# A change to a kernel

A Trainium2 kernel in raw Bass. Each change is traced through the code before it is run; then its result is given, and at the end why.

## The inputs

From the reference program:

~~~python
kernel_name = 'mk_flamingo_gated_d1_seqx_r4_f37d0c'
~~~

The reference program's inputs, by name, type and shape:

~~~text
x: float32 [32, 128, 256]
ctx_1024: float32 [32, 128, 256]
g_xattn: float32 [1]
g_ffn: float32 [1]
L0_xattn_w_q: float32 [256, 256]
L0_xattn_b_q: float32 [256]
L0_xattn_w_k: float32 [256, 256]
L0_xattn_b_k: float32 [256]
L0_xattn_w_v: float32 [256, 256]
L0_xattn_b_v: float32 [256]
L0_xattn_w_o: float32 [256, 256]
L0_xattn_b_o: float32 [256]
L0_ffn_W1: float32 [8, 256, 1024]
L0_ffn_b1: float32 [8, 1024]
L0_ffn_W2: float32 [8, 1024, 256]
L0_ffn_b2: float32 [8, 256]
L0_ffn_Wr: float32 [256, 8]
L0_ffn_br: float32 [8]
~~~

## The kernel

This version passes the check below. Parts that the changes do not touch are left out, as marked.

~~~python
import concourse.bass as bass
from concourse import mybir
from contextlib import ExitStack
F32 = mybir.dt.float32
F16 = mybir.dt.float16
BF16 = mybir.dt.bfloat16
I32 = mybir.dt.int32
ALU = mybir.AluOpType
ACT = mybir.ActivationFunctionType
AX = mybir.AxisListType.X
P = 128
B, S, D = 32, 128, 256
T = B * S
HEADS, DK = 16, 16
KC = D // P
H = 1024
HC = H // P
E = 8
GT = 2
NG = B // GT
PAIRS = HEADS // 2
VA = DK + 1
WIDE = 6
MANY = 8
PRODUCTS = ((0, 0), (0, 1), (1, 0), (0, 2), (2, 0), (1, 1))
STACK = len(PRODUCTS) * DK
QUADS = 4 * GT
EPS = 1e-5
MASKED = 1e30
SPAN = 4
STEP = 2.0 ** 31
FUTURE = 2.0 ** 28
TILE = 2 * P
REG = T + TILE
ROW = D + E + 8
MAIN_TILES = (2 * T + E * (TILE - 1)) // TILE
ALL_TILES = E * T // TILE
EARLY = 4
RING = 8
X_SCALE = 1024.0
OFF_BIG = 1.0e6
def padding(eng, env, experts):
    eng.wait_ge(env["pad_rows_ready"], 1)
    for e in experts:
        place = eng.value_load(env["padplace"][0:1, e:e + 1], min_val=0, max_val=E * REG)
        eng.dma_start(env["xs_dram"][bass.ds(place, TILE), :].rearrange("(h p) r -> p h r", h=2),
                      env["padrow"][:, :].unsqueeze(1).to_broadcast([P, 2, ROW])).then_inc(env["pads_in"], 16)
def load_weights(sp, wts, w_dram, e, done):
    for layer in range(2):
        sp.dma_start(wts[:, e, 4096 * layer:4096 * (layer + 1)], w_dram[e, layer]).then_inc(done, 16)
class Links:
    def __init__(self, eng, sem):
        self.eng, self.sem, self.k = eng, sem, 0
    def __call__(self, ins):
        self.k += 1
        ins.then_inc(self.sem, 1)
        self.eng.wait_ge(self.sem, self.k)
    def later(self, ins):
        self.k += 1
        ins.then_inc(self.sem, 1)
    def wait(self):
        self.eng.wait_ge(self.sem, self.k)
    def restart(self):
        if self.k:
            self.eng.sem_clear(self.sem)
        self.k = 0
def there(g):
    return 0 <= g < NG if isinstance(g, int) else True
def bass_flamingo(nc, x, ctx_in, g_xattn, g_ffn, w_q, b_q, w_k, b_k, w_v, b_v, w_o, b_o,
                  W1, b1, W2, b2, Wr, br, out):
    xs_dram = nc.dram_tensor("token_rows", [E * REG + TILE, ROW], F32, kind="Internal").ap()
    w_dram = nc.dram_tensor("split_weights", [E, 2, P, 2 * 2048], F16, kind="Internal").ap()
    with ExitStack() as stack:
        def sb(name, shape, dt=F32):
            return stack.enter_context(nc.sbuf_tensor(name, shape, dt))
        def sem(name):
            return stack.enter_context(nc.semaphore(name))
        wts = sb("wts", [P, E, 4 * 2048], F16)
# ... lines 79 to 88 left out
        ident = sb("ident", [P, P])
# ... lines 90 to 106 left out
        all_slots = sb("all_slots", [P, B, 8], I32)
        b1t = sb("b1t", [P, E, HC])
        gscale, hscale, yscale = sb("gscale", [P, E]), sb("hscale", [P, E]), sb("yscale", [P, E])
# ... lines 110 to 114 left out
        mostint = sb("mostint", [1, 1], I32)
        tile_no = sb("tile_no", [1, MAIN_TILES])
# ... lines 117 to 119 left out
        tile_expert, tile_row = sb("tile_expert", [1, ALL_TILES], I32), sb("tile_row", [1, ALL_TILES], I32)
        numbers_made, pad_rows_ready, table_ready = sem("numbers_made"), sem("pad_rows_ready"), sem("table_ready")
        b1_sums, b1_total, most_ready, most_total = sem("b1_sums"), sem("b1_total"), sem("most_ready"), sem("most_total")
        scales_ready, weights_in, pads_in = sem("scales_ready"), sem("weights_in"), sem("pads_in")
        rows_placed, ties_in, row_in = sem("rows_placed"), sem("ties_in"), [sem(f"row_in{i}") for i in range(RING)]
        first_xs = [sb(f"xs{i}", [P, 2, ROW]) for i in range(2)]
        bank = [stack.enter_context(nc.psum_tensor(f"bank{i}", [P, 512], F32)) for i in range(8)]
        MOSTS, B1SUM = bank[3][0:1, 0:P], bank[4][:, 0:E]
        env = dict(locals())
        attention_and_routing(nc, env)
        experts(nc, env)
def attention_and_routing(nc, env):
# ... lines 132 to 134 left out
     b1t, stage, split, all_slots, wts, tile_no_int, numbers_made, weights_in) = (env[k] for k in (
         "x", "ctx_in", "g_xattn", "g_ffn", "w_q", "b_q", "w_k", "b_k", "w_v", "b_v", "w_o", "b_o",
         "W1", "b1", "W2", "Wr", "br", "out", "xs_dram", "w_dram", "bank", "qst", "kst", "qfull", "kfull", "ident",
         "negident", "qsteps", "ksteps", "earlier", "ones16", "rank1", "rank0", "ones8", "region0",
         "base", "mostsel", "tgx", "tgf", "gates_in", "power", "wscale", "wsquares", "padrow",
         "b1t", "stage", "split", "all_slots", "wts", "tile_no_int", "numbers_made", "weights_in"))
    with ExitStack() as stack:
        def sb(name, shape, dt=F32):
            return stack.enter_context(nc.sbuf_tensor(name, shape, dt))
        def sem(name):
            return stack.enter_context(nc.semaphore(name))
# ... lines 146 to 156 left out
        q_rest, k_rest = (sb(name, [P, 2, GT * P]) for name in ("q_rest", "k_rest"))
        va = [sb(f"va{i}", [P, GT, HEADS, VA]) for i in range(2)]
        rowmax = [sb(f"rowmax{i}", [P, 4], BF16) for i in range(2)]
        cover = [env["first_xs"][i // 2][:, :, :].rearrange("p h r -> p (h r)")[:, 256 * (i % 2):256 * (i % 2) + 256]
                 .bitcast(BF16).rearrange("p (a k) -> p a k", a=4) for i in range(4)]
        probs = [sb(f"probs{i}", [P, 4, P]) for i in range(4)]
        rden = sb("rden", [P, HEADS])
        ao = [sb(f"ao{i}", [P, HEADS, DK]) for i in range(2)]
        aoT = [sb(f"aoT{i}", [P, KC, P]) for i in range(2)]
        x2 = [sb(f"x2_{i}", [P, GT, D]) for i in range(2)]
        pay = [sb(f"pay{i}", [P, GT, ROW]) for i in range(2)]
        x2T = sb("x2T", [P, KC, GT * P])
        bn, bn1 = sb("bn", [P, GT, 6]), sb("bn1", [P, GT, 6])
        mv1, mv2 = sb("mv1", [P, GT, 2]), sb("mv2", [P, GT, 2])
        rs1, rs2 = sb("rs1", [P, GT]), sb("rs2", [P, GT])
# ... lines 172 to 182 left out
        BT = bank[0]
        PJA, PJB = bank[1], bank[2]
        SB = [bank[3], bank[4]]
        TB = [bank[5], bank[6]]
        OB = bank[7]
        ALLSUM = PJA[:, GT * MANY * E:GT * MANY * E + 4]
# ... lines 189 to 194 left out
        scattered = [[sem(f"scattered{b}_{i}") for i in range(2)] for b in range(GT)]
        var1_ready, rstd1_ready, xn_ready = sem("var1_ready"), sem("rstd1_ready"), sem("xn_ready")
        cT_psum, cT_ready = sem("cT_psum"), sem("cT_ready")
        xT_psum, xT_ready = sem("xT_psum"), sem("xT_ready")
# ... lines 199 to 207 left out
        o_psum, x2_ready = sem("o_psum"), sem("x2_ready")
        xb_ready = sem("xb_ready")
        var2_ready, rstd2_ready, xn2_ready = sem("var2_ready"), sem("rstd2_ready"), sem("xn2_ready")
        x2T_psum, x2T_ready = sem("x2T_psum"), sem("x2T_ready")
        r_psum, logits_read, shifted_ready = sem("r_psum"), sem("logits_read"), sem("shifted_ready")
        ex_ready, pos_psum, pos_read = sem("ex_ready"), sem("pos_psum"), sem("pos_read")
        slots_ready = sem("slots_ready")
# ... lines 215 to 234 left out
        def free_bt(pe, g, k):
            w = bt_before(g, k)
            if w:
                pe.wait_ge(*w)
        def loop_over_groups(eng, it):
            turn = 2 * EARLY
            def written_out(lo, hi):
                for g in range(lo, hi):
                    it(g, g % 2, g // 2, g < turn, g - 1 < turn)
# ... lines 244 to 252 left out
        def half_of(e, layer, part, stays, c):
            if stays:
                at = 4096 * layer + 2048 * part
                return wts[:, bass.ds(e, 1), at + c.start:at + c.stop].rearrange("p a n -> p (a n)")
            return split[layer][:, part, c]
        def arrived(eng, sems, g, par, dmas=1, ok=True):
            if ok:
                eng.wait_ge(sems[par], (g - par) * (8 * dmas) + 16 * dmas)
        def settled(eng):
            eng.sem_inc(waits_taken, 1)
        def when(eng, ok, s, value):
            if ok:
                eng.wait_ge(s, value)
        with nc.Block() as block:
            @block.sync
            def _(sp):
                def load(dst, src, done=params):
                    sp.dma_start(dst, src).then_inc(done, 16)
                def group_rows(a, g):
                    return a[bass.ds(g * (GT * P), GT * P), :].rearrange("(b p) d -> p b d", p=P)
# ... lines 273 to 352 left out
                sp.wait_ge(env["pads_in"], 16 * E)
                sp.wait_ge(env["rows_placed"], 1)
                for j in range(2):
                    row = sp.value_load(env["tile_row"][0:1, j:j + 1], min_val=0, max_val=E * REG)
                    sp.dma_start(env["first_xs"][j][:, :, :],
                                 xs_dram[bass.ds(row, TILE), :].rearrange("(h p) r -> p h r", h=2)
                                 ).then_inc(env["row_in"][j], 16)
            @block.gpsimd
            def _(pool):
                step = Links(pool, pool_steps)
# ... lines 363 to 395 left out
                def it(g, par, half, stays, stayed):
                    for n in range(QUADS):
                        if n in (1, 5) and there(g - 1):
                            b = n // 4
                            pool.wait_ge(var2_ready, (g - 1) * GT + b + 1)
                            pool.tensor_tensor(rs2[:, b:b + 1], mv2[:, b, 1:2], power[:, 0:1],
                                               ALU.pow).then_inc(rstd2_ready, 1)
                        if n == 2 and there(g):
                            arrived(pool, x_loaded, g, par)
                            when(pool, there(g - 2), x2_ready, (g - 1) * GT)
                            pool.wait_ge(bias_ready, 1)
                            pool.tensor_tensor(xb[par][:, :, :], xin[par][:, :, :],
                                               bo_all[:, :].unsqueeze(1).to_broadcast([P, GT, D]),
                                               ALU.add).then_inc(xb_ready, 1)
                        if there(g):
                            pool.wait_ge(max_ready, g * QUADS + n + 1)
                            settled(pool)
                            when(pool, n >= 4 or there(g - 1), st_psum, g * QUADS + n - 3)
                            settled(pool)
                            pool.affine_select(out=cover[n % 4][:, :, :],
                                               in_=rowmax[n % 2][:, :].unsqueeze(2).to_broadcast([P, 4, P]),
                                               compare_op=ALU.is_ge, fill=MASKED, base=0, pattern=[[0, 4], [-1, P]],
                                               channel_multiplier=1).then_inc(cover_ready, 1)
                        if n in (3, 4, 6, 7) and there(g - 2):
                            b, r = divmod((3, 4, 6, 7).index(n), 2)
                            if n == 3:
                                pool.wait_ge(slots_ready, g - 1)
                                settled(pool)
                            pool.indirect_dma_start(
                                out=xs_dram[:, :],
                                out_offset=bass.IndirectOffsetOnAxis(ap=slots[par][:, b, r:r + 1], axis=0),
                                in_=pay[par][:, b, :], in_offset=None,
                                bounds_check=E * REG - 1, oob_is_err=False).then_inc(scattered[b][par], 16)
                        if n == 7 and there(g + 2):
                            pool.wait_ge(var1_ready, g + 3)
                            when(pool, there(g + 1), xn_ready, g + 2)
                            pool.tensor_tensor(rs1[:, :], mv1[:, :, 1], power[:, 0:GT],
                                               ALU.pow).then_inc(rstd1_ready, 1)
# ... lines 434 to 458 left out
            def _(act):
                def first_part(g, g1, par, n):
                    w, dst, ps, psum, done, restacked = (
                        (1, keys, k_psum, PJB, k_first, kst_ready) if n == 1 else
                        (0, queries, q_psum, PJA, q_first, qst_ready))
                    act.wait_ge(ps, g1 + 1)
                    arrived(act, restacked, g, par, 6, there(g))
                    for odd in range(2):
                        last = act.activation(dst[:, 0, odd, :], psum[:, 256 * odd:256 * odd + 256],
                                              ACT.Identity, bias=bqk[:, w, odd:odd + 1])
                    last.then_inc(done, 1)
                def it(g, par, half, stays, stayed):
                    g1, p1 = g + 1, 1 - par
                    for n in range(QUADS):
# ... lines 473 to 508 left out
                        if n in (2, 6) and there(g - 1):
                            b = n // 4
                            act.wait_ge(x2T_psum, (g - 1) * GT + b + 1)
                            when(act, there(g - 2), r_psum, g - 1)
                            act.activation(x2T[:, :, b * P:(b + 1) * P],
                                           BT[:, 0:D].rearrange("p (k t) -> p k t", k=KC),
                                           ACT.Copy).then_inc(x2T_ready, 1)
                        if (n == 3 and there(g - 1)) or (n == 7 and there(g)):
                            b, tg = (1, g - 1) if n == 3 else (0, g)
                            act.wait_ge(aoT_psum, tg * GT + b + 1)
# ... lines 519 to 540 left out
            def _(dve):
# ... lines 542 to 551 left out
                step.later(dve.tensor_copy(base[:, :], ints[:, 2, :]))
                dve.tensor_scalar(negident[:, :], ident[:, :], -1.0, None, ALU.mult).then_inc(dve_consts, 1)
                step.wait()
                def variance(src, bn_, mv, done):
                    step(dve.bn_stats(bn_, src))
                    step(dve.bn_aggr(mv, bn_))
                    dve.tensor_scalar_add(mv[:, 1:2], mv[:, 1:2], EPS).then_inc(done, 1)
                def rest(g1, n):
                    w, dst, left, psum, first, done = ((1, keys, k_rest, PJB, k_first, k_left) if n == 1 else
                                                       (0, queries, q_rest, PJA, q_first, q_left))
                    dve.wait_ge(first, g1 + 1)
                    when(dve, there(g1 - 1), queries_ready if w == 0 else keys_ready, g1)
                    for odd in range(2):
                        last = dve.scalar_tensor_tensor(
                            out=left[:, odd, :], in0=psum[:, 256 * odd:256 * odd + 256],
                            scalar=bqk[:, w, odd:odd + 1], in1=dst[:, 0, odd, :], op0=ALU.add, op1=ALU.subtract)
                    last.then_inc(done, 1)
                def third(g1, p1, n):
                    dst, left, second, done, restacked = (
                        (keys, k_rest, k_second, keys_ready, kst_ready) if n == 2 else
                        (queries, q_rest, q_second, queries_ready, qst_ready))
                    dve.wait_ge(second, g1 + 1)
                    arrived(dve, restacked, g1 - 1, 1 - p1, 6, there(g1 - 1))
                    dve.tensor_tensor(dst[:, 2, :, :], left[:, :, :], dst[:, 1, :, :], ALU.subtract).then_inc(done, 1)
                def normalise(g, b):
                    t = g * GT + b
                    dve.wait_ge(pv_psum, (t + 1) * 4)
                    when(dve, there(g - 1), aoT_psum, t - 1)
                    o = OB[:, 0:HEADS * VA].rearrange("p (h v) -> p h v", h=HEADS)
                    step(dve.reciprocal(rden[:, :], o[:, :, DK]))
                    dve.tensor_tensor(ao[b][:, :, :], o[:, :, 0:DK],
                                      rden[:, :].unsqueeze(2).to_broadcast([P, HEADS, DK]),
                                      ALU.mult).then_inc(ao_ready, 1)
                def residual(g, b, psum, i):
                    t = g * GT + b
                    dve.wait_ge(o_psum, t + 1)
                    dve.wait_ge(xb_ready, g + 1)
                    arrived(dve, x2_stored, g - 2, i, 1, there(g - 2))
                    dve.scalar_tensor_tensor(out=x2[i][:, b, :], in0=psum[:, 0:D], scalar=tgx[:, 0:1],
                                             in1=xb[i][:, b, :], op0=ALU.mult, op1=ALU.add).then_inc(x2_ready, 1)
                    dve.wait_ge(x2_ready, t + 1)
                    variance(x2[i][:, b, :], bn[:, b, :], mv2[:, b, :], var2_ready)
                def norm2(g, b, i):
                    dve.wait_ge(rstd2_ready, g * GT + b + 1)
                    arrived(dve, scattered[b], g - 2, i, 2, there(g - 2))
                    dve.tensor_scalar(pay[i][:, b, 0:D], x2[i][:, b, :], mv2[:, b, 0:1], rs2[:, b:b + 1],
                                      ALU.subtract, ALU.mult).then_inc(xn2_ready, 1)
                def over_ranks(a):
                    return a.unsqueeze(2).to_broadcast([P, GT, 8, E])
# ... lines 601 to 739 left out
            def _(pe):
                pe.wait_ge(dve_consts, 1)
                def transposes(parts, done):
                    for i, (src, n) in enumerate(parts):
                        last = pe.transpose(BT[:, i * P:(i + 1) * P], src, ident[:, :])
                    last.then_inc(done, 1)
                def product(psum, lhsT, rhs):
                    for k in range(KC):
                        last = pe.matmul(psum, lhsT(k), rhs(k), start=k == 0, stop=k == KC - 1)
                    return last
                def it(g, par, half, stays, stayed):
                    g1, p1 = g + 1, 1 - par
                    for n in range(QUADS):
# ... lines 753 to 859 left out
                        if n in (2, 6) and there(g - 1):
                            b = n // 4
                            pe.wait_ge(xn2_ready, (g - 1) * GT + b + 1)
                            free_bt(pe, g, 2 if n == 2 else 4)
                            transposes([(pay[p1][:, b, k * P:(k + 1) * P], 0) for k in range(KC)], x2T_psum)
                        if (n == 3 and there(g - 1)) or (n == 7 and there(g)):
                            b, tg = (1, g - 1) if n == 3 else (0, g)
                            pe.wait_ge(ao_ready, tg * GT + b + 1)
# ... lines 868 to 884 left out
    small, tile_no = env["small"], env["tile_no"][:, 0:n]
    past, te, ts = env["past"][:, 0:n, :], env["te"][:, 0:n], env["ts"][:, 0:n]
    tile_expert, tile_row = env["tile_expert"][:, lo:hi], env["tile_row"][:, lo:hi]
    def by_tile(a):
        return a.unsqueeze(1).to_broadcast([1, n, E])
# ... lines 890 to 899 left out
def tile_table(dve, step, env):
# ... lines 901 to 938 left out
    step(dve.tensor_scalar(small[:, 1, :].bitcast(I32), wscale[:, 1, :].bitcast(I32), -1.0, 254 * one,
                           ALU.mult, ALU.add))
    dve.tensor_tensor(yscale[:, :], small[:, 0, :], small[:, 1, :], ALU.mult).then_inc(scales_ready, 1)
def experts(nc, env):
    (out, b2, xs_dram, w_dram, bank, wts, ident, region0, base, mostsel, wscale, wsquares, padrow,
     b1t, all_slots, gscale, hscale, yscale, mostint, tile_no, tile_expert, tile_row, weights_in, first_xs) = (
         env[k] for k in (
             "out", "b2", "xs_dram", "w_dram", "bank", "wts", "ident", "region0", "base", "mostsel",
             "wscale", "wsquares", "padrow", "b1t", "all_slots", "gscale", "hscale", "yscale",
             "mostint", "tile_no", "tile_expert", "tile_row", "weights_in", "first_xs"))
    with ExitStack() as stack:
        def sb(name, shape, dt=F32):
            return stack.enter_context(nc.sbuf_tensor(name, shape, dt))
        def sem(name):
            return stack.enter_context(nc.semaphore(name))
        b2_all = sb("b2_all", [P, E, D])
        xs = first_xs + [sb(f"xs{i}", [P, 2, ROW]) for i in range(2, RING)]
        xh = [sb(f"xh{i}", [P, 2, KC, TILE], F16) for i in range(2)]
        hf = sb("hf", [P, HC, TILE])
        hh = [sb(f"hh{i}", [P, 2, HC, TILE], F16) for i in range(2)]
        yb = [sb(f"yb{i}", [P, 2, D]) for i in range(2)]
        yg = [sb(f"yg{i}", [P, 2, D]) for i in range(2)]
        XT = bank[0]
        HB = bank[1:5]
        YB = [bank[5], bank[6]]
        b2_in = sem("b2_in")
        row_in = env["row_in"]
        added = [sem(f"added{i}") for i in range(2)]
        xT_psum, xhi_ready, xlo_ready = sem("xT_psum"), sem("xhi_ready"), sem("xlo_ready")
        h_psum, gelu_ready, split_ready = sem("h_psum"), sem("gelu_ready"), sem("split_ready")
        y_psum, yb_ready, yg_ready = sem("y_psum"), sem("yb_ready"), sem("yg_ready")
        rest_ready = sem("rest_ready")
        dve_steps, pool_steps, waits_taken = sem("dve_steps"), sem("pool_steps"), sem("waits_taken")
        def settled(eng):
            eng.sem_inc(waits_taken, 1)
        def pipeline(eng, it, lo, hi):
            def peeled(a, b):
                for i in range(a, b):
                    it(i, i % RING, lambda k, i=i: lo <= i + k < hi)
            first = -(-(lo + 1) // RING) * RING if hi > MAIN_TILES else hi
            rounds = (hi - 3 - first) // RING if hi > MAIN_TILES else 0
            peeled(lo - 2, first)
            if rounds:
                with eng.Fori(0, rounds) as u:
                    for m in range(RING):
                        it(u * RING + (first + m), m, lambda k: True)
            peeled(first + RING * rounds, hi)
        def all_tiles(eng, it):
            pipeline(eng, it, 0, MAIN_TILES)
            ties = eng.value_load(mostint[0:1, 0:1], min_val=0, max_val=E)
            with eng.If(ties > 2):
                eng.wait_ge(rest_ready, 1)
                pipeline(eng, it, MAIN_TILES, ALL_TILES)
        def when(eng, ok, s, value):
            if ok:
                eng.wait_ge(s, value)
        def before(i, n):
            return i >= n if isinstance(i, int) else True
        def expert_of(eng, i):
            return eng.value_load(tile_expert[0:1, bass.ds(i, 1)], min_val=0, max_val=E - 1)
        def added_value(i):
            return i * 16 + 16
        with nc.Block() as block:
            @block.sync
            def _(sp):
                def it(i, m, there):
                    if there(2) and not (isinstance(i, int) and i < 0):
                        j = i + 2
                        when(sp, before(j, RING), added[1], added_value(j - RING))
                        settled(sp)
                        row = sp.value_load(tile_row[0:1, bass.ds(j, 1)], min_val=0, max_val=E * REG)
                        sp.dma_start(xs[(m + 2) % RING][:, :, :],
                                     xs_dram[bass.ds(row, TILE), :].rearrange("(h p) r -> p h r", h=2)
                                     ).then_inc(row_in[(m + 2) % RING], 16)
                    if isinstance(i, int) and i == -1:
                        sp.dma_start(b2_all[:, :, :].rearrange("p e d -> p (e d)"), b2.partition_broadcast(P)).then_inc(b2_in, 16)
                    if isinstance(i, int) and -1 <= i <= 1:
                        for e in {-1: (EARLY,), 0: (EARLY + 1,), 1: range(EARLY + 2, E)}[i]:
                            sp.wait_ge(weights_in, 16 * 2 * e)
                            load_weights(sp, wts, w_dram, e, weights_in)
                all_tiles(sp, it)
                sp.wait_ge(weights_in, 16 * 2 * E)
                sp.wait_ge(b2_in, 16)
            @block.gpsimd
            def _(pool):
                def it(i, m, there):
                    if there(0):
                        for half in range(2):
                            pool.wait_ge(yg_ready, i * 2 + half + 1)
                            when(pool, half == 1 or before(i, 1), added[1 - half],
                                 added_value(i if half == 1 else i - 1))
                            settled(pool)
                            numbers = xs[m][:, half, D + E:D + E + 1].bitcast(I32)
                            pool.indirect_dma_start(
                                out=out[:, :], out_offset=bass.IndirectOffsetOnAxis(ap=numbers, axis=0),
                                in_=yg[m % 2][:, half, :], in_offset=None, compute_op=ALU.add
                                ).then_inc(added[half], 16)
                def last(tiles):
                    for half in range(2):
                        pool.wait_ge(added[half], added_value(tiles - 1))
                pipeline(pool, it, 0, MAIN_TILES)
                last(MAIN_TILES)
                ties = pool.value_load(mostint[0:1, 0:1], min_val=0, max_val=E)
                with pool.If(ties > 2):
                    pipeline(pool, it, MAIN_TILES, ALL_TILES)
                    last(ALL_TILES)
            @block.scalar
            def _(act):
                def it(i, m, there):
                    if there(2):
                        act.wait_ge(xT_psum, i + 3)
                        when(act, before(i + 2, 2), h_psum, (i + 1) * 4)
                        act.activation(xh[m % 2][:, 0, :, :], XT[:, :].rearrange("p (k t) -> p k t", k=KC), ACT.Copy,
                                       scale=X_SCALE).then_inc(xhi_ready, 1)
                    if there(1):
                        e = expert_of(act, i + 1)
                        for quarter in range(4):
                            act.wait_ge(h_psum, (i + 1) * 4 + quarter + 1)
                            when(act, before(i + 1, 1), split_ready, i * 4 + quarter + 1)
                            for c in (2 * quarter, 2 * quarter + 1):
                                last = act.activation(
                                    hf[:, c, :], HB[quarter][:, c % 2 * TILE:(c % 2 + 1) * TILE],
                                    ACT.Gelu, bias=b1t[:, bass.ds(e, 1), c], scale=gscale[:, bass.ds(e, 1)])
                            last.then_inc(gelu_ready, 1)
                    if there(0):
                        e = expert_of(act, i)
                        act.wait_ge(yb_ready, i + 1)
                        when(act, before(i, 2), added[1], added_value(i - 2))
                        for half in range(2):
                            act.activation(yg[m % 2][:, half, :], yb[m % 2][:, half, :], ACT.Copy,
                                           scale=xs[m][:, half, bass.ds(e + D, 1)]).then_inc(yg_ready, 1)
                all_tiles(act, it)
            @block.vector
            def _(dve):
                step = Links(dve, dve_steps)
                def it(i, m, there):
                    if there(2):
                        dve.wait_ge(xhi_ready, i + 3)
                        dve.scalar_tensor_tensor(out=xh[m % 2][:, 1, :, :].rearrange("p k t -> p (k t)"),
                                                 in0=XT[:, :], scalar=X_SCALE,
                                                 in1=xh[m % 2][:, 0, :, :].rearrange("p k t -> p (k t)"),
                                                 op0=ALU.mult, op1=ALU.subtract).then_inc(xlo_ready, 1)
                    if there(1):
                        e = expert_of(dve, i + 1)
                        b = (m + 1) % 2
                        for quarter in range(4):
                            c = slice(2 * quarter, 2 * quarter + 2)
                            dve.wait_ge(gelu_ready, (i + 1) * 4 + quarter + 1)
                            when(dve, quarter == 0 and before(i + 1, 2), y_psum, i)
                            high = hh[b][:, 0, c, :].rearrange("p c t -> p (c t)")
                            full = hf[:, c, :].rearrange("p c t -> p (c t)")
                            step(dve.tensor_scalar(high, full, hscale[:, bass.ds(e, 1)], None, ALU.mult))
                            dve.scalar_tensor_tensor(out=hh[b][:, 1, c, :].rearrange("p c t -> p (c t)"), in0=full,
                                                     scalar=hscale[:, bass.ds(e, 1)], in1=high,
                                                     op0=ALU.mult, op1=ALU.subtract).then_inc(split_ready, 1)
                    if there(0):
                        e = expert_of(dve, i)
                        if isinstance(i, int) and i == 0:
                            dve.wait_ge(b2_in, 16)
                        dve.wait_ge(y_psum, i + 1)
                        when(dve, before(i, 2), yg_ready, (i - 1) * 2)
                        dve.scalar_tensor_tensor(out=yb[m % 2][:, :, :],
                                                 in0=YB[m % 2][:, :].rearrange("p (h d) -> p h d", h=2),
                                                 scalar=yscale[:, bass.ds(e, 1)],
                                                 in1=b2_all[:, bass.ds(e, 1), :].to_broadcast([P, 2, D]),
                                                 op0=ALU.mult, op1=ALU.add).then_inc(yb_ready, 1)
                    settled(dve)
                    step.restart()
                settled(dve)
                step.restart()
                pipeline(dve, it, 0, MAIN_TILES)
                ties = dve.value_load(mostint[0:1, 0:1], min_val=0, max_val=E)
                with dve.If(ties > 2):
                    for lo in range(MAIN_TILES, ALL_TILES, MAIN_TILES):
                        step(dve.tensor_scalar(tile_no[:, :], tile_no[:, :], float(MAIN_TILES), None, ALU.add))
                        rows_of_tiles(dve, step, env, lo, min(lo + MAIN_TILES, ALL_TILES))
                    dve.sem_inc(rest_ready, 1)
                    step.restart()
                    pipeline(dve, it, MAIN_TILES, ALL_TILES)
            @block.tensor
            def _(pe):
                expert = {}
                def it(i, m, there):
                    if there(0):
                        expert[0] = expert[1] if m > 0 and not isinstance(i, int) else expert_of(pe, i)
                    if there(1):
                        expert[1] = expert_of(pe, i + 1)
                    if there(2):
                        pe.wait_ge(row_in[(m + 2) % RING], row_value(i + 2, (m + 2) % RING))
                        when(pe, before(i + 2, 1), xlo_ready, i + 2)
                        for k in range(KC):
                            for half in range(2):
                                at = k * TILE + half * P
                                last = pe.transpose(XT[:, at:at + P], xs[(m + 2) % RING][:, half, k * P:(k + 1) * P],
                                                    ident[:, :])
                        last.then_inc(xT_psum, 1)
                    if there(1):
                        b = (m + 1) % 2
                        terms = [(wp, xp, k) for wp, xp in ((0, 0), (0, 1), (1, 0)) for k in range(KC)]
                        pe.wait_ge(xlo_ready, i + 2)
                        pe.wait_ge(weights_in, expert[1] * (16 * 2) + 16 * 2)
                        settled(pe)
                        for c in range(HC):
                            when(pe, c % 2 == 0 and before(i + 1, 1), gelu_ready, i * 4 + c // 2 + 1)
                            for q, (wp, xp, k) in enumerate(terms):
                                at = wp * 2048 + k * H + c * P
                                last = pe.matmul(HB[c // 2][:, c % 2 * TILE:(c % 2 + 1) * TILE],
                                                 wts[:, bass.ds(expert[1], 1), at:at + P], xh[b][:, xp, k, :],
                                                 start=q == 0, stop=q == 5)
                            if c % 2 == 1:
                                last.then_inc(h_psum, 1)
                    if there(0):
                        b = m % 2
                        when(pe, before(i, 2), yb_ready, i - 1)
                        terms = [(hp, wp, c) for quarter in range(4) for hp, wp in ((0, 0), (1, 0), (0, 1))
                                 for c in (2 * quarter, 2 * quarter + 1)]
                        for half in range(2):
                            for q, (hp, wp, c) in enumerate(terms):
                                if half == 0 and q % 6 == 0:
                                    pe.wait_ge(split_ready, i * 4 + q // 6 + 1)
                                at = 4096 + wp * 2048 + c * D
                                last = pe.matmul(YB[b][:, half * D:(half + 1) * D],
                                                 hh[b][:, hp, c, half * P:(half + 1) * P],
                                                 wts[:, bass.ds(expert[0], 1), at:at + D], start=q == 0, stop=q == 23)
                        last.then_inc(y_psum, 1)
                def row_value(i, m):
                    return (i - m) * (16 // RING) + 16
                all_tiles(pe, it)
def kernel(**inputs):
    import numpy as np
    import concourse.bacc as bacc
    from concourse.bass_utils import run_bass_kernel_spmd as run
    a = {k: np.asarray(v) for k, v in inputs.items()}
    order = np.arange(D).reshape(PAIRS, 2, DK).transpose(1, 2, 0).reshape(D)
    def w(name):
        return a["L0_xattn_w_" + name].T
    def bias(name):
        return a["L0_xattn_b_" + name]
    arrays = {
        "x": a["x"].reshape(T, D),
        "ctx_in": a["ctx_1024"].reshape(T, D),
        "g_xattn": a["g_xattn"], "g_ffn": a["g_ffn"],
        "w_q": w("q")[:, order], "b_q": bias("q")[order].reshape(2, P).T,
        "w_k": w("k")[:, order], "b_k": bias("k")[order].reshape(2, P).T,
        "w_v": w("v"), "b_v": bias("v"), "w_o": w("o"), "b_o": bias("o"),
        "W1": a["L0_ffn_W1"], "b1": a["L0_ffn_b1"].reshape(E, HC, P).transpose(2, 0, 1),
        "W2": a["L0_ffn_W2"], "b2": a["L0_ffn_b2"].reshape(E * D),
        "Wr": a["L0_ffn_Wr"], "br": a["L0_ffn_br"],
    }
    arrays = {k: np.ascontiguousarray(v) for k, v in arrays.items()}
    nc = bacc.Bacc("TRN2", target_bir_lowering=False, num_devices=1)
    aps = [nc.dram_tensor(f"in_{k}", v.shape, mybir.dt.from_np(v.dtype), kind="ExternalInput").ap()
           for k, v in arrays.items()]
    out = nc.dram_tensor("out_rows", [T + P, D], F32, kind="ExternalOutput").ap()
    bass_flamingo(nc, *aps, out)
    r = run(nc, [{f"in_{k}": v for k, v in arrays.items()}], core_ids=[0])
    return r.results[0]["out_rows"][:T].reshape(B, S, D)
~~~

## The check

Each version is built for the chip and then run in the instruction-level simulator with its race detector on. The run must end, and the outputs must be finite and agree with the reference within bounds. A version can fail by a data race, a semaphore race, a deadlock, NaN or inf, wrong values, a read of memory that it has not written, or a refusal by the build. The simulator fills memory that was never written with NaN and refuses most reads of bytes that still belong to an earlier tile.

## Change 1, to the kernel above

~~~diff
--- before.py
+++ after.py
@@ -38,6 +38,7 @@
 EARLY = 4
 RING = 8
 X_SCALE = 1024.0
+LOADS = 2 * KC + 1
 OFF_BIG = 1.0e6
 def padding(eng, env, experts):
     eng.wait_ge(env["pad_rows_ready"], 1)
@@ -45,6 +46,16 @@
         place = eng.value_load(env["padplace"][0:1, e:e + 1], min_val=0, max_val=E * REG)
         eng.dma_start(env["xs_dram"][bass.ds(place, TILE), :].rearrange("(h p) r -> p h r", h=2),
                       env["padrow"][:, :].unsqueeze(1).to_broadcast([P, 2, ROW])).then_inc(env["pads_in"], 16)
+def load_rows(sp, env, where, xh, j):
+    row = sp.value_load(where, min_val=0, max_val=E * REG)
+    rows = env["xs_dram"][bass.ds(row, TILE), :]
+    for part in range(2):
+        for k in range(KC):
+            at = (part * D + k * P) // 2
+            sp.dma_start(xh[:, part, k, :], rows[:, at:at + P // 2].bitcast(F16),
+                         transpose=True).then_inc(env["row_in"][j], 16)
+    sp.dma_start(env["gates"][j][:, :, :], rows[:, D:].rearrange("(h p) r -> p h r", h=2)
+                 ).then_inc(env["row_in"][j], 16)
 def load_weights(sp, wts, w_dram, e, done):
     for layer in range(2):
         sp.dma_start(wts[:, e, 4096 * layer:4096 * (layer + 1)], w_dram[e, layer]).then_inc(done, 16)
@@ -122,7 +133,8 @@
         b1_sums, b1_total, most_ready, most_total = sem("b1_sums"), sem("b1_total"), sem("most_ready"), sem("most_total")
         scales_ready, weights_in, pads_in = sem("scales_ready"), sem("weights_in"), sem("pads_in")
         rows_placed, ties_in, row_in = sem("rows_placed"), sem("ties_in"), [sem(f"row_in{i}") for i in range(RING)]
-        first_xs = [sb(f"xs{i}", [P, 2, ROW]) for i in range(2)]
+        first_xh = [sb(f"xh{i}", [P, 2, KC, TILE], F16) for i in range(2)]
+        gates = [sb(f"gates{i}", [P, 2, ROW - D]) for i in range(RING)]
         bank = [stack.enter_context(nc.psum_tensor(f"bank{i}", [P, 512], F32)) for i in range(8)]
         MOSTS, B1SUM = bank[3][0:1, 0:P], bank[4][:, 0:E]
         env = dict(locals())
@@ -157,14 +169,16 @@
         q_rest, k_rest = (sb(name, [P, 2, GT * P]) for name in ("q_rest", "k_rest"))
         va = [sb(f"va{i}", [P, GT, HEADS, VA]) for i in range(2)]
         rowmax = [sb(f"rowmax{i}", [P, 4], BF16) for i in range(2)]
-        cover = [env["first_xs"][i // 2][:, :, :].rearrange("p h r -> p (h r)")[:, 256 * (i % 2):256 * (i % 2) + 256]
-                 .bitcast(BF16).rearrange("p (a k) -> p a k", a=4) for i in range(4)]
+        cover = [env["first_xh"][i // 2][:, i % 2, :, :].rearrange("p k t -> p (k t)").bitcast(BF16)
+                 .rearrange("p (a k) -> p a k", a=4) for i in range(4)]
         probs = [sb(f"probs{i}", [P, 4, P]) for i in range(4)]
         rden = sb("rden", [P, HEADS])
         ao = [sb(f"ao{i}", [P, HEADS, DK]) for i in range(2)]
         aoT = [sb(f"aoT{i}", [P, KC, P]) for i in range(2)]
         x2 = [sb(f"x2_{i}", [P, GT, D]) for i in range(2)]
         pay = [sb(f"pay{i}", [P, GT, ROW]) for i in range(2)]
+        split_row = [[pay[i][:, b, 0:D].bitcast(F16) for b in range(GT)] for i in range(2)]
+        x2n = [q_rest[:, 0, :], k_rest[:, 0, :]]
         x2T = sb("x2T", [P, KC, GT * P])
         bn, bn1 = sb("bn", [P, GT, 6]), sb("bn1", [P, GT, 6])
         mv1, mv2 = sb("mv1", [P, GT, 2]), sb("mv2", [P, GT, 2])
@@ -208,6 +222,7 @@
         o_psum, x2_ready = sem("o_psum"), sem("x2_ready")
         xb_ready = sem("xb_ready")
         var2_ready, rstd2_ready, xn2_ready = sem("var2_ready"), sem("rstd2_ready"), sem("xn2_ready")
+        row_high, row_low = sem("row_high"), sem("row_low")
         x2T_psum, x2T_ready = sem("x2T_psum"), sem("x2T_ready")
         r_psum, logits_read, shifted_ready = sem("r_psum"), sem("logits_read"), sem("shifted_ready")
         ex_ready, pos_psum, pos_read = sem("ex_ready"), sem("pos_psum"), sem("pos_read")
@@ -353,10 +368,7 @@
                 sp.wait_ge(env["pads_in"], 16 * E)
                 sp.wait_ge(env["rows_placed"], 1)
                 for j in range(2):
-                    row = sp.value_load(env["tile_row"][0:1, j:j + 1], min_val=0, max_val=E * REG)
-                    sp.dma_start(env["first_xs"][j][:, :, :],
-                                 xs_dram[bass.ds(row, TILE), :].rearrange("(h p) r -> p h r", h=2)
-                                 ).then_inc(env["row_in"][j], 16)
+                    load_rows(sp, env, env["tile_row"][0:1, j:j + 1], env["first_xh"][j], j)
             @block.gpsimd
             def _(pool):
                 step = Links(pool, pool_steps)
@@ -400,6 +412,12 @@
                             pool.wait_ge(var2_ready, (g - 1) * GT + b + 1)
                             pool.tensor_tensor(rs2[:, b:b + 1], mv2[:, b, 1:2], power[:, 0:1],
                                                ALU.pow).then_inc(rstd2_ready, 1)
+                        if n in (3, 7) and there(g - 1):
+                            b = n // 4
+                            pool.wait_ge(row_high, (g - 1) * GT + b + 1)
+                            settled(pool)
+                            pool.tensor_tensor(split_row[1 - par][b][:, D:2 * D], x2n[b], split_row[1 - par][b][:, 0:D],
+                                               ALU.subtract).then_inc(row_low, 1)
                         if n == 2 and there(g):
                             arrived(pool, x_loaded, g, par)
                             when(pool, there(g - 2), x2_ready, (g - 1) * GT)
@@ -420,6 +438,9 @@
                             b, r = divmod((3, 4, 6, 7).index(n), 2)
                             if n == 3:
                                 pool.wait_ge(slots_ready, g - 1)
+                                settled(pool)
+                            if r == 0:
+                                pool.wait_ge(row_low, (g - 2) * GT + b + 1)
                                 settled(pool)
                             pool.indirect_dma_start(
                                 out=xs_dram[:, :],
@@ -512,7 +533,9 @@
                             when(act, there(g - 2), r_psum, g - 1)
                             act.activation(x2T[:, :, b * P:(b + 1) * P],
                                            BT[:, 0:D].rearrange("p (k t) -> p k t", k=KC),
-                                           ACT.Copy).then_inc(x2T_ready, 1)
+                                           ACT.Copy, scale=1.0 / X_SCALE).then_inc(x2T_ready, 1)
+                            arrived(act, scattered[b], g - 3, p1, 2, there(g - 3))
+                            act.activation(split_row[p1][b][:, 0:D], x2n[b], ACT.Copy).then_inc(row_high, 1)
                         if (n == 3 and there(g - 1)) or (n == 7 and there(g)):
                             b, tg = (1, g - 1) if n == 3 else (0, g)
                             act.wait_ge(aoT_psum, tg * GT + b + 1)
@@ -555,12 +578,15 @@
                 def variance(src, bn_, mv, done):
                     step(dve.bn_stats(bn_, src))
                     step(dve.bn_aggr(mv, bn_))
-                    dve.tensor_scalar_add(mv[:, 1:2], mv[:, 1:2], EPS).then_inc(done, 1)
+                    dve.tensor_scalar(mv[:, 1:2], mv[:, 1:2], EPS, X_SCALE ** -2, ALU.add, ALU.mult).then_inc(done, 1)
                 def rest(g1, n):
                     w, dst, left, psum, first, done = ((1, keys, k_rest, PJB, k_first, k_left) if n == 1 else
                                                        (0, queries, q_rest, PJA, q_first, q_left))
                     dve.wait_ge(first, g1 + 1)
                     when(dve, there(g1 - 1), queries_ready if w == 0 else keys_ready, g1)
+                    rows = (g1 - 2) * GT + 1 if w == 0 else (g1 - 2) * GT
+                    when(dve, there(g1 - 2) if w == 0 else there(g1 - 3), row_low, rows)
+                    when(dve, there(g1 - 2) if w == 0 else there(g1 - 3), x2T_psum, rows)
                     for odd in range(2):
                         last = dve.scalar_tensor_tensor(
                             out=left[:, odd, :], in0=psum[:, 256 * odd:256 * odd + 256],
@@ -593,8 +619,9 @@
                     variance(x2[i][:, b, :], bn[:, b, :], mv2[:, b, :], var2_ready)
                 def norm2(g, b, i):
                     dve.wait_ge(rstd2_ready, g * GT + b + 1)
-                    arrived(dve, scattered[b], g - 2, i, 2, there(g - 2))
-                    dve.tensor_scalar(pay[i][:, b, 0:D], x2[i][:, b, :], mv2[:, b, 0:1], rs2[:, b:b + 1],
+                    when(dve, there(g - 1), row_low, g * GT - 1 + b)
+                    when(dve, there(g - 1), x2T_psum, g * GT - 1 + b)
+                    dve.tensor_scalar(x2n[b], x2[i][:, b, :], mv2[:, b, 0:1], rs2[:, b:b + 1],
                                       ALU.subtract, ALU.mult).then_inc(xn2_ready, 1)
                 def over_ranks(a):
                     return a.unsqueeze(2).to_broadcast([P, GT, 8, E])
@@ -861,7 +888,7 @@
                             b = n // 4
                             pe.wait_ge(xn2_ready, (g - 1) * GT + b + 1)
                             free_bt(pe, g, 2 if n == 2 else 4)
-                            transposes([(pay[p1][:, b, k * P:(k + 1) * P], 0) for k in range(KC)], x2T_psum)
+                            transposes([(x2n[b][:, k * P:(k + 1) * P], 0) for k in range(KC)], x2T_psum)
                         if (n == 3 and there(g - 1)) or (n == 7 and there(g)):
                             b, tg = (1, g - 1) if n == 3 else (0, g)
                             pe.wait_ge(ao_ready, tg * GT + b + 1)
@@ -941,30 +968,27 @@
     dve.tensor_tensor(yscale[:, :], small[:, 0, :], small[:, 1, :], ALU.mult).then_inc(scales_ready, 1)
 def experts(nc, env):
     (out, b2, xs_dram, w_dram, bank, wts, ident, region0, base, mostsel, wscale, wsquares, padrow,
-     b1t, all_slots, gscale, hscale, yscale, mostint, tile_no, tile_expert, tile_row, weights_in, first_xs) = (
+     b1t, all_slots, gscale, hscale, yscale, mostint, tile_no, tile_expert, tile_row, weights_in, first_xh, gates) = (
          env[k] for k in (
              "out", "b2", "xs_dram", "w_dram", "bank", "wts", "ident", "region0", "base", "mostsel",
              "wscale", "wsquares", "padrow", "b1t", "all_slots", "gscale", "hscale", "yscale",
-             "mostint", "tile_no", "tile_expert", "tile_row", "weights_in", "first_xs"))
+             "mostint", "tile_no", "tile_expert", "tile_row", "weights_in", "first_xh", "gates"))
     with ExitStack() as stack:
         def sb(name, shape, dt=F32):
             return stack.enter_context(nc.sbuf_tensor(name, shape, dt))
         def sem(name):
             return stack.enter_context(nc.semaphore(name))
         b2_all = sb("b2_all", [P, E, D])
-        xs = first_xs + [sb(f"xs{i}", [P, 2, ROW]) for i in range(2, RING)]
-        xh = [sb(f"xh{i}", [P, 2, KC, TILE], F16) for i in range(2)]
+        xh = first_xh + [sb(f"xh{i}", [P, 2, KC, TILE], F16) for i in range(2, RING)]
         hf = sb("hf", [P, HC, TILE])
         hh = [sb(f"hh{i}", [P, 2, HC, TILE], F16) for i in range(2)]
         yb = [sb(f"yb{i}", [P, 2, D]) for i in range(2)]
         yg = [sb(f"yg{i}", [P, 2, D]) for i in range(2)]
-        XT = bank[0]
         HB = bank[1:5]
         YB = [bank[5], bank[6]]
         b2_in = sem("b2_in")
         row_in = env["row_in"]
         added = [sem(f"added{i}") for i in range(2)]
-        xT_psum, xhi_ready, xlo_ready = sem("xT_psum"), sem("xhi_ready"), sem("xlo_ready")
         h_psum, gelu_ready, split_ready = sem("h_psum"), sem("gelu_ready"), sem("split_ready")
         y_psum, yb_ready, yg_ready = sem("y_psum"), sem("yb_ready"), sem("yg_ready")
         rest_ready = sem("rest_ready")
@@ -1006,10 +1030,7 @@
                         j = i + 2
                         when(sp, before(j, RING), added[1], added_value(j - RING))
                         settled(sp)
-                        row = sp.value_load(tile_row[0:1, bass.ds(j, 1)], min_val=0, max_val=E * REG)
-                        sp.dma_start(xs[(m + 2) % RING][:, :, :],
-                                     xs_dram[bass.ds(row, TILE), :].rearrange("(h p) r -> p h r", h=2)
-                                     ).then_inc(row_in[(m + 2) % RING], 16)
+                        load_rows(sp, env, tile_row[0:1, bass.ds(j, 1)], xh[(m + 2) % RING], (m + 2) % RING)
                     if isinstance(i, int) and i == -1:
                         sp.dma_start(b2_all[:, :, :].rearrange("p e d -> p (e d)"), b2.partition_broadcast(P)).then_inc(b2_in, 16)
                     if isinstance(i, int) and -1 <= i <= 1:
@@ -1028,7 +1049,7 @@
                             when(pool, half == 1 or before(i, 1), added[1 - half],
                                  added_value(i if half == 1 else i - 1))
                             settled(pool)
-                            numbers = xs[m][:, half, D + E:D + E + 1].bitcast(I32)
+                            numbers = gates[m][:, half, E:E + 1].bitcast(I32)
                             pool.indirect_dma_start(
                                 out=out[:, :], out_offset=bass.IndirectOffsetOnAxis(ap=numbers, axis=0),
                                 in_=yg[m % 2][:, half, :], in_offset=None, compute_op=ALU.add
@@ -1045,11 +1066,6 @@
             @block.scalar
             def _(act):
                 def it(i, m, there):
-                    if there(2):
-                        act.wait_ge(xT_psum, i + 3)
-                        when(act, before(i + 2, 2), h_psum, (i + 1) * 4)
-                        act.activation(xh[m % 2][:, 0, :, :], XT[:, :].rearrange("p (k t) -> p k t", k=KC), ACT.Copy,
-                                       scale=X_SCALE).then_inc(xhi_ready, 1)
                     if there(1):
                         e = expert_of(act, i + 1)
                         for quarter in range(4):
@@ -1066,18 +1082,12 @@
                         when(act, before(i, 2), added[1], added_value(i - 2))
                         for half in range(2):
                             act.activation(yg[m % 2][:, half, :], yb[m % 2][:, half, :], ACT.Copy,
-                                           scale=xs[m][:, half, bass.ds(e + D, 1)]).then_inc(yg_ready, 1)
+                                           scale=gates[m][:, half, bass.ds(e, 1)]).then_inc(yg_ready, 1)
                 all_tiles(act, it)
             @block.vector
             def _(dve):
                 step = Links(dve, dve_steps)
                 def it(i, m, there):
-                    if there(2):
-                        dve.wait_ge(xhi_ready, i + 3)
-                        dve.scalar_tensor_tensor(out=xh[m % 2][:, 1, :, :].rearrange("p k t -> p (k t)"),
-                                                 in0=XT[:, :], scalar=X_SCALE,
-                                                 in1=xh[m % 2][:, 0, :, :].rearrange("p k t -> p (k t)"),
-                                                 op0=ALU.mult, op1=ALU.subtract).then_inc(xlo_ready, 1)
                     if there(1):
                         e = expert_of(dve, i + 1)
                         b = (m + 1) % 2
@@ -1123,19 +1133,10 @@
                         expert[0] = expert[1] if m > 0 and not isinstance(i, int) else expert_of(pe, i)
                     if there(1):
                         expert[1] = expert_of(pe, i + 1)
-                    if there(2):
-                        pe.wait_ge(row_in[(m + 2) % RING], row_value(i + 2, (m + 2) % RING))
-                        when(pe, before(i + 2, 1), xlo_ready, i + 2)
-                        for k in range(KC):
-                            for half in range(2):
-                                at = k * TILE + half * P
-                                last = pe.transpose(XT[:, at:at + P], xs[(m + 2) % RING][:, half, k * P:(k + 1) * P],
-                                                    ident[:, :])
-                        last.then_inc(xT_psum, 1)
                     if there(1):
                         b = (m + 1) % 2
                         terms = [(wp, xp, k) for wp, xp in ((0, 0), (0, 1), (1, 0)) for k in range(KC)]
-                        pe.wait_ge(xlo_ready, i + 2)
+                        pe.wait_ge(row_in[(m + 1) % RING], row_value(i + 1, (m + 1) % RING))
                         pe.wait_ge(weights_in, expert[1] * (16 * 2) + 16 * 2)
                         settled(pe)
                         for c in range(HC):
@@ -1143,7 +1144,7 @@
                             for q, (wp, xp, k) in enumerate(terms):
                                 at = wp * 2048 + k * H + c * P
                                 last = pe.matmul(HB[c // 2][:, c % 2 * TILE:(c % 2 + 1) * TILE],
-                                                 wts[:, bass.ds(expert[1], 1), at:at + P], xh[b][:, xp, k, :],
+                                                 wts[:, bass.ds(expert[1], 1), at:at + P], xh[(m + 1) % RING][:, xp, k, :],
                                                  start=q == 0, stop=q == 5)
                             if c % 2 == 1:
                                 last.then_inc(h_psum, 1)
@@ -1162,7 +1163,7 @@
                                                  wts[:, bass.ds(expert[0], 1), at:at + D], start=q == 0, stop=q == 23)
                         last.then_inc(y_psum, 1)
                 def row_value(i, m):
-                    return (i - m) * (16 // RING) + 16
+                    return (i - m) * (16 * LOADS // RING) + 16 * LOADS
                 all_tiles(pe, it)
 def kernel(**inputs):
     import numpy as np
~~~

### Trace

1. The hunks, in order.
- `LOADS = 2 * KC + 1` = 5. `load_rows` issues four transposing loads into `xh[:, part, k, :]` and one plain load into `gates[j]`, each +16 on `row_in[j]`.
- `first_xs` becomes `first_xh` (2 x [P,2,2,256] F16); `gates` (8 x [P,2,16]) is new; `cover` aliases `first_xh`.
- `split_row` is an F16 view of `pay`; `x2n` aliases `q_rest[:,0]` and `k_rest[:,0]`; `row_high` and `row_low` are new.
- SP's first loads, pool's low half and its scatter wait, act's scale and high half.
- DVE: `variance`, the waits of `rest`, the output and waits of `norm2`. PE: the transpose source.
- Experts: an `xh` ring of 8; `XT` and its three semaphores are removed; gate and number reads, the PE wait and `row_value` change.

2. Shapes in `load_rows`. ROW = 256+8+8 = 272 floats. For part 0, `at` is 0 and 64; for part 1, 128 and 192. Each slice of 64 floats is 128 F16, so the source is [256,128] and the destination [128,256]. That is a transpose of 2-byte data into SBUF, issued from SP, with destination offsets that are multiples of 512 bytes inside `xh`. The Trainium skill's DMA constraints include HWDGE, an SBUF destination, a 2-byte dtype and a partition count that is a multiple of 16; these hold. `rows[:, D:]` gives 16 floats, rearranged to [128,2,16], which equals `gates[j]`. A start row of at most E*REG plus 256 stays inside E*REG+TILE.

3. Could two transposing streams corrupt one another? The skill names that danger for different streams. Every printed `transpose=True` is in `load_rows`, always called on `sp`, so there is one stream. The other SP loads are plain copies, and a transpose next to ordinary DMAs needs nothing.

4. `row_in` counts. `(i - m) * (16*5//8) + 80` is 80 for tile 0, 160 for tile 8 and 240 for tile 16. Five DMAs of 16 give 80 per use. Can a wait of 80 pass with a sixth DMA's increments? Tile j+8 is loaded only after `added[1]` reaches `added_value(j)`, and that scatter follows `yg_ready`, `yb_ready`, `y_psum` and PE's own wait for tile j. Only the five intended DMAs can fill the count.

5. Ring reuse in experts. The same `added[1]` wait covers the PE reads of `xh[j % 8]`, act's `gates[m]` scale and the number reads of half 1. Half 0's scatter is also covered: pool waits `added[0]` for tile i before it issues half 1 of tile i. Act and pool do not wait on `row_in`, but their chain runs through `y_psum`, after PE's wait. Columns `e` and `E` of `gates` are the old `D+e` and `D+E`.

6. The removed block. The waits on `xT_psum`, `xhi_ready` and `xlo_ready` go with it. Did `xlo_ready` protect anything else? It guarded `XT` and the old two-slot `xh`, both gone. HB reuse still waits `gelu_ready`, `hf` reuse `split_ready`, `hh` reuse `y_psum`, YB reuse `yb_ready`. DVE's `step` links are still waited before `restart`.

7. Scaling. The variance becomes (var+EPS)*2^-20. The `power` fill is left out; as a reciprocal square root it makes `rs2` 1024 times larger. Is `variance` shared with the first norm, which would scale `xn`? Its call there is not printed. Pool waits `var1_ready` at g+3 before using both columns for group g+2, so one increment per group; `variance` handles one block and increments once per call, as `var2_ready` needs two. The printed counts fit a separate path for norm 1. Act undoes the factor with `scale=1.0 / X_SCALE`, so routing sees the old values exactly, up to powers of two. A normalised row of 256 cannot exceed about 16, so 16384 fits F16.

8. Bits on the way. `pay` now carries F16 pairs inside F32 words. A finite F16 is below 0x7C00 in magnitude, and an F32 NaN or inf needs upper bits 0x7F80 or above, so no pair looks like NaN. Padding rows come from `padrow`, whose fill is left out; zeros remain zeros in F16.

9. `x2n[0]` on `q_rest`. In iteration g, `norm2(g-1,0)` writes it; PE and act read it at n=2, pool at n=3. The queries `rest(g+1)` then waits for `row_low` and `x2T_psum` at (g-1)*2+1, which is exactly block 0 of group g-1. For g=5 that is 9, and group 4 block 0 is the ninth increment. Act's read is covered because pool's `row_low` follows `row_high`.

10. `x2n[1]` on `k_rest`. Keys `rest(g+1)` at n=1 waits for (g-1)*2, all of group g-2; for g=5 that is 8, groups 0 to 3. The guard `there(g1-3)` is `there(g-2)`, so the first wait, at g=2, is 2. `norm2(g,b)` waits for 2g-1+b, its own block of group g-1: for g=1, b=0 that is 1; for b=1, 2.

11. Can `norm2` overwrite a rest that is still needed? Act's `second` is awaited by `third`, and `third` reads `left` on DVE. The DVE call positions are left out; `third` has keys at n=2, and `rs2` for block 1 is made at n=5. For queries, the guard in step 9 places `rest` after `norm2` block 0. The links in `variance` wait on later DVE instructions in that strict FIFO queue before the next `norm2`. The printed order is consistent.

12. Deadlock? Queries `rest` needs `row_low` from pool at n=3, placed before pool's `max_ready` wait of n=3, and `row_high` from act at n=2. Keys `rest` needs pool's n=7 of the previous iteration, again before that trip's `max_ready`. Act's wait for group g-3's scatter meets DMAs issued by pool one iteration earlier, n=3,4 or 6,7. Nothing on these chains depends on the later act instruction.

13. `pay` reuse after DVE lost its `scattered` wait. Act now waits for group g-3, same parity `p1`, before the high half; pool's low half follows `row_high`. What of DVE's gate columns? Their lines are left out. Softmax exp, reported by `ex_ready`, depends on block 1's `x2T`, and `arrived(act, scattered[b], ...)` comes directly after that activation in act's order. So gates built from the exp are ordered after both blocks' scatter waits. A number column written earlier cannot be checked from the printed lines.

14. The scatter. It reads the high half, low half and gates: `slots_ready` covers routing, and `row_low` at (g-2)*2+b+1 covers both halves, since pool saw `row_high` before it. For g=2: 1, then 2. Both r=1 scatters follow their r=0 wait on the same queue.

15. Space and `cover`. Experts shrink: 8*2176+2*2048 = 21504 bytes become 8*2048+8*128 = 17408. Attention grows by 5120-4352 = 768 bytes; its total cannot be formed. `cover` is 512 two-byte elements, 1024 bytes, one `part` of `first_xh`, and the SP load keeps its `pads_in` and `rows_placed` waits.

16. Weighing. No printed line shows a fault. The riskiest new access is the `x2n` alias on `q_rest` and `k_rest`, closed by the waits of `rest` on `row_low` and `x2T_psum`. Residual risk lies in the unseen `pay` number writes and in the builder's handling of the transposed load at a register offset. The forecast is a pass.

Verdict before the run: it passes the check (chance of passing: 75 in 100).

### Result

The version passed the check. It also gave the right result on a Trainium2 chip.

## Why change 1 passed

A near version failed with a data race:

~~~text
RaceCondition: Single-core race (core 0)
READ(pay1) without proper synchronization with prior op WRITE(pay1) which is Pool instruction #315, but this READ is only synchronized with Pool instructions through #313. The current op is SDMA packets on SWDGE queue 0 (qPoolDynamic) engines 0,1,2,3,4,5,6,7,8,9,10,11,12,13,14,15 (#62 on engine 0).
Prior Instruction I-1856 :  PL TensorTensor out=[dt.float16@pay1_set+800:[[1088, 128], [1, 256]]] in=[dt.float32@k_rest_set:[[512, 128], [1, 256]], dt.float16@pay1_set+544:[[1088, 128], [1, 256]]] op=AluOpType.subtract  update:S[row_low]++1
[cut]
~~~

From that version to this one:

~~~diff
--- before.py
+++ after.py
@@ -439,4 +439,7 @@
                             if n == 3:
                                 pool.wait_ge(slots_ready, g - 1)
+                                settled(pool)
+                            if r == 0:
+                                pool.wait_ge(row_low, (g - 2) * GT + b + 1)
                                 settled(pool)
                             pool.indirect_dma_start(
~~~

The easiest place to break was the scatter out of `pay`. Before the change DVE's `norm2` wrote `pay[i][:, b, 0:D]`; now act writes the high half and Pool itself writes the low half with `pool.tensor_tensor(split_row[1 - par][b][:, D:2 * D], ...)`, reported by `row_low`. The indirect DMA that reads `pay[par][:, b, :]` stands on the same Pool queue, but issue order there does not complete the write.

The near version lacks only `if r == 0:` with `pool.wait_ge(row_low, (g - 2) * GT + b + 1)` and a `settled(pool)`. Its message names the pair: Pool instruction #315, the TensorTensor subtract into `pay1` with `update:S[row_low]++1`, and a qPoolDynamic DMA reading `pay1` while ordered with Pool only through #313. That issue order on Pool does not cover Pool's own DMAs comes from the message.

In the passing version the wait names exactly block b of group g-2: 1 and 2 for g=2, 3 and 4 for g=3. Pool's subtract follows its wait on `row_high`, so `row_low` covers both halves. The r=1 scatter follows the r=0 wait on the same queue. This version passed the simulator and gave the right result on a chip; the near version on a chip is not run.

The trace in hindsight. The forecast was right. Step 14 decided it: `row_low` at `(g-2)*2+b+1`, 1 then 2 for g=2, covers both halves, and r=1 follows r=0. Step 16 called the `x2n` alias the riskiest access; the near version's run shows a failure at the scatter instead, though step 14 had closed it.

Steps 7, 8, 11 and 13 rested in part on left-out lines: the `power` fill and norm 1's variance, the `padrow` fill, DVE's call order, and the gate and number writes into `pay`. The pass shows that these gave no fault in the run made, and that the builder accepts the transposed load at a register offset.

To carry over. When the writer of a buffer moves onto the queue that also issues the DMA reading it, check that a wait or an explicit drain ahead of the DMA covers that writer's completion for the exact block; Pool's issue order did not satisfy the race detector here.
